# A change to a kernel

A Trainium2 kernel in raw Bass. Each change is traced through the code before it is run; then its result is given, and at the end why.

## The inputs

From the reference program:

~~~python
kernel_name = 'mk_gnn_resnorm_d1_gnn_r16_bf87d7'
_drawn_inputs = setup_inputs
def setup_inputs(seed: int=0):
    np.random.seed(seed)
    _w = jnp.asarray
    def _rec_inputs():
        import jax
        import jax.numpy as jnp
        _gk = jax.random.key(seed)
        x = 0.0002542 + 0.9999 * jax.random.normal(jax.random.fold_in(_gk, 1), (6250, 128), jnp.float32)
        src = jax.random.randint(jax.random.fold_in(_gk, 2), (100000,), 0, 6250, jnp.int32)
        dst = jnp.minimum((6250 * jax.random.uniform(jax.random.fold_in(_gk, 3), (100000,)) ** 2.0).astype(jnp.int32), 99999)
        _o = jnp.argsort(dst, stable=True)
        src = src[_o]
        dst = dst[_o]
        edge_type_4 = jax.random.randint(jax.random.fold_in(_gk, 12), (100000,), 0, 4, jnp.int32)
        return (x, src, dst, edge_type_4)
    x, src, dst, edge_type_4 = _rec_inputs()
    def _L0_gnn_setup():
        import jax, jax.numpy as jnp
        import numpy as np
        N_NODES = 6250
        N_EDGES = 40000
        D = 128
        N_REL = 4
        N_LAYERS = 3
        def _rgcn_conv(x, edge_index, edge_type, W, root, bias):
            src, dst = (edge_index[0], edge_index[1])
            x_src = x[src]
            out = x @ root + bias
            for r in range(N_REL):
                mask = (edge_type == r).astype(x.dtype)
                s = jax.ops.segment_sum(x_src * mask[:, None], dst, num_segments=N_NODES)
                c = jax.ops.segment_sum(mask, dst, num_segments=N_NODES)
                mean = s / jnp.maximum(c, 1.0)[:, None]
                out = out + mean @ W[r]
            return out
        key = jax.random.key(seed)
        k = jax.random.split(key, 6)
        edge_index = jax.random.randint(k[0], (2, N_EDGES), 0, N_NODES, dtype=jnp.int32)
        edge_type = jax.random.randint(k[1], (N_EDGES,), 0, N_REL, dtype=jnp.int32)
        x_init = jax.random.normal(k[2], (N_NODES, D), dtype=jnp.float32)
        scale = 1.0 / np.sqrt(D)
        weights = jax.random.normal(k[3], (N_LAYERS, N_REL, D, D), dtype=jnp.float32) * scale
        roots = jax.random.normal(k[4], (N_LAYERS, D, D), dtype=jnp.float32) * scale
        biases = jax.random.normal(k[5], (N_LAYERS, D), dtype=jnp.float32) * 0.01
        return {'edge_index': edge_index, 'edge_type': edge_type, 'x_init': x_init, 'weights': weights, 'roots': roots, 'biases': biases}
    _L0_gnn_all = _L0_gnn_setup()
    _L0_gnn_in = {k: v for k, v in _L0_gnn_all.items() if k in ('weights', 'roots', 'biases')}
    del _L0_gnn_all
    return {'x': x, 'src': src, 'dst': dst, 'edge_type_4': edge_type_4, 'L0_gnn_weights': _L0_gnn_in['weights'], 'L0_gnn_roots': _L0_gnn_in['roots'], 'L0_gnn_biases': _L0_gnn_in['biases']}
def setup_inputs(seed=0):
    import zlib
    import numpy as np
    out = dict(_drawn_inputs(seed))
    spreads = {}
    factors = {'L0_gnn_biases': 7.639}
    for name, (base, spread) in spreads.items():
        noise = np.random.default_rng([zlib.crc32(name.encode()), seed]).standard_normal(out[name].shape)
        drawn = base * np.exp(spread * noise) if base else spread * noise
        out[name] = jnp.asarray(drawn.astype(out[name].dtype))
    for name, factor in factors.items():
        out[name] = (out[name] * factor).astype(out[name].dtype)
    return out
~~~

## The kernel

This version passes the check below. Parts that the changes do not touch are left out, as marked.

~~~python
import itertools
import math
import numpy as np
import concourse.bass as bass
import concourse.mybir as mybir
from contextlib import ExitStack
F32 = mybir.dt.float32
I32 = mybir.dt.int32
U8 = mybir.dt.uint8
BF16 = mybir.dt.bfloat16
F16 = mybir.dt.float16
F32R = mybir.dt.float32r
# ... lines 13 to 15 left out
P = 128
D = 128
NR = 4
NL = 3
RW = 1024
FAR = 1000000
# ... lines 22 to 34 left out
class Plan:
    def __init__(self, N, E):
        self.N, self.E = N, E
        self.NP = NP = -(-E // RW)
# ... lines 39 to 80 left out
        assert self.straight.stop <= len(self.win)
# ... lines 82 to 87 left out
        assert P not in self.reaches
        self.KH = []
        self.most = np.full(2 * NP, 2.0 * FAR, np.float32)
# ... lines 91 to 114 left out
        assert self.W[0] <= self.D
# ... lines 116 to 132 left out
def schedule(pl, R, first, spare):
# ... lines 134 to 150 left out
        if it[0] in "BD":
# ... lines 152 to 154 left out
    for li in range(NL):
# ... lines 156 to 172 left out
        for w in range(pl.D, W):
            assert li
# ... lines 175 to 217 left out
        after = [min([c for c in range(1, W) if pl.need[pl.win[c][0]] > k], default=W) for k in late]
# ... lines 219 to 256 left out
        while True:
# ... lines 258 to 336 left out
            elif n < NS or dense:
# ... lines 338 to 342 left out
                elif not step_pool():
                    assert nx
# ... lines 345 to 353 left out
def rgcn_kernel(nc, x, src, dst, typ, weights, roots, biases, c_ident, c_iota, c_tri, c_col, c_need,
                c_most, c_odd, c_odd16, c_irep, out):
    N, E = x.shape[0], src.shape[0]
    pl = Plan(N, E)
    NP, NG, NT, NB, NSL, TH = pl.NP, pl.NG, pl.NT, pl.NB, pl.NSL, pl.TH
# ... lines 359 to 372 left out
    FULL = E // RW
    REST = E - FULL * RW
# ... lines 375 to 387 left out
    assert set(pl.stride[:pl.D]) == {pl.stride[0]}
# ... lines 389 to 397 left out
    NOX = 4
# ... lines 399 to 411 left out
        for n, it in enumerate(items):
# ... lines 413 to 448 left out
        last = [n for n, g in enumerate(pl.sparse[li]) if pl.need[g] <= k]
# ... lines 450 to 452 left out
        for it in items:
# ... lines 454 to 457 left out
        for it in items:
# ... lines 459 to 467 left out
    for li, it in ((li, it) for li, items in enumerate(layers) for it in items):
# ... lines 469 to 482 left out
    with ctx:
        sb = lambda name, shape, dt=F32: ctx.enter_context(nc.sbuf_tensor(name, shape, dt))
# ... lines 485 to 522 left out
        cfi = sb("cfi", [NP, 3, 2, 2], I32)
        cf4 = sb("cf4", [NR, 2, NP])
        delta, most_w, over_by = sb("delta", [P, W]), sb("most_w", [P, W]), sb("over_by", [P, W])
        flag_i = sb("flag_i", [1, 1], I32)
        flagf = sb("flagf", [1, 2])
        brow = sb("brow", [1, 2, NP], I32)
        idxc = sb("idxc", [P, NT4], I32)
# ... lines 530 to 534 left out
        wt = sb("wt", [P, NL, NR, D])
# ... lines 536 to 549 left out
        assert W - DN <= 3 * NR
        def weights_of(w):
            a = quarter(w)
            return cinvr[a:a + NR, w // 3, :] if w < DN else wt[a:a + NR, 0, (w - DN) // 3, :]
        cnt = sb("cnt", [NR, P])
        xidx = sb("xidx", [P, NXT], I32)
# ... lines 556 to 561 left out
        with nc.sbuf_tensor("V", [P, vsize], F32) as V:
# ... lines 563 to 567 left out
        blk, tmpi, tmp2 = (V[:, 4 * WB + i * TH:4 * WB + (i + 1) * TH].bitcast(I32) for i in range(3))
# ... lines 569 to 592 left out
        RX = RW + 2
        early = 10 * RX + (scn + 1) // 2
        room = early + P + 2 * (NP + 2)
        KX = [NR * pl.stride[w] for w in pl.straight]
        tail_at, OX = room + NB * P, max(KX) + 2
        with nc.sbuf_tensor("rows", [P, tail_at + NOX * OX], F32) as U:
            pass
        okx = [U[:, tail_at + b * OX:tail_at + (b + 1) * OX] for b in range(NOX)]
        xe = [flat(s, s + 1)[:, 0:k] for s, k in zip(XS, KX)]
        xn = U[:, room:room + NB * P].rearrange("p (k f) -> p k f", f=D)
        onesf = U[:, early:early + P]
        carry = U[0:2, early + P:early + P + 2 * (NP + 2)].rearrange("r (a c) -> r a c", a=2)
        row = lambda i, dt=F32: U[0:NP, i * RX:i * RX + RW].bitcast(dt)
        a_src, a_typ, a_idx, a_dstf, a_rel = row(0, I32), row(1, I32), row(3), row(4), row(5)
        a_dstx = U[0:NP, 2 * RX:3 * RX].bitcast(I32)
        a_dst = a_dstx[:, 1:RW + 1]
        odd, upper2, own, vB, vA = row(0, I32), row(1, I32), row(7), row(8), row(9)
        T0, T1, T2 = row(3), row(4), row(5)
        mine, high, low, a_w = row(5, I32), row(8, I32), row(9, I32), row(6)
        sc = U[:, 10 * RX:10 * RX + (scn + 1) // 2].bitcast(F16)
        m16 = U[:, 6 * RX:6 * RX + (scn + 1) // 2].bitcast(F16)
        mask0 = ring[:, 0:(scn + 1) // 2].bitcast(F16)
        brep = U[:, 3 * RX:3 * RX + (scn + 1) // 2].bitcast(F16)
        rep_of = lambda i: brep[:, 0:pl.span[i] * pl.parts[pl.phases[i][0]]].rearrange("p (b t) -> p b t", t=pl.span[i])
        xs = sb("xs", [P, 2, NB, D], F32R)
        with nc.sbuf_tensor("afull", [P, AF, PIECE, KD], F32R) as afull:
            pass
        gs = sb("gs", [P, 2, 2 * 2 * D], F32R)
        okb = sb("okb", [P, 6, NR * P + 2], F32R)
        over = 2 * 4 * D + 6 * (NR * P + 2)
        if over < AF * PIECE * KD:
            sb("afull_rest", [P, AF * PIECE * KD - over])
        over = max(over, AF * PIECE * KD)
        aring = sb("aring", [P, AS, CH, KD], F16)
        def counts(w, s):
            if small_counts[w]:
                return aring[:, s].rearrange("p i c -> p (i c)").bitcast(U8)[:, 0:CH * KD].rearrange("p (i c) -> p i c", c=KD)
            return aring[:, s]
        rest = tail_at + NOX * OX - (2 * NB * P + over + AS * CH * KD // 2)
        if rest > 0:
            sb("rest", [P, rest])
        psGR, psRB = ps("psGR", [P, 512]), ps("psRB", [P, 512])
        psG, psR = psGR[:, 0:P], psRB[:, 0:P]
        part = [psGR, psRB]
        psY = [ps("psY0", [P, 512]), ps("psY1", [P, 512])]
        psT = [ps("psT0", [P, 512]), ps("psT1", [P, 512])]
        psD, psB = ps("psD", [P, 512]), ps("psB", [P, 512])
        psC = [psD, psB]
        assert RW == 1024
        same = [psRB[0:NP, :], psB[0:NP, :]]
        xbank = [psT[v % 2] for v in range(len(pl.straight))]
        headed = -(-((scn + 1) // 2) // P)
        in_t = in_w + (NL - 1) * (NR + 1)
        ring_of = {j: headed + j - in_t for j in range(in_t, min(in_t + 4 * R - headed, NXT))}
        ring_of.update({j: j - in_t - (4 * R - headed) for j in range(in_t + 4 * R - headed, NXT)})
        def x_row(j):
            if j < in_s:
                return flat(XS[j // 4], XS[j // 4] + 1)[:, j % 4 * P:(j % 4 + 1) * P]
            if j < in_w:
                return V[:, vfree + (j - in_s) * P:vfree + (j - in_s + 1) * P]
            if j < in_t:
                l, r = divmod(j - in_w, NR + 1)
                return wt[:, 1 + l, r, :] if r < NR else rt[:, 1 + l, :]
            return ring[:, ring_of[j] * P:(ring_of[j] + 1) * P]
        tbank = lambda u: (psT + psY)[u % TB]
        banks_of = lambda li, w: psC[pl.second[li][w]]
        names = ("s_e0 s_e1 s_e2 s_k0 s_k1 s_c s_x0 s_x1 s_x2 s_b s_w0 s_w1 s_fill s_idx s_dst s_tot s_prod s_end s_car s_aw s_vio "
                 "s_tp s_tev s_fl s_small s_sm s_st s_xt s_pb s_pc s_pv s_pu "
                 "s_ym s_rm s_yev s_rev s_tA s_tV s_S s_pe s_acc s_fin s_sq s_sd s_no s_v2 s_v3 "
                 "s_mask s_copy s_rep s_bd s_oh s_dn s_fd s_fp s_wd s_mb s_xa s_cv tSP tPE tACT tDVE tPOOL gd gp s_xw s_n1 "
                 "s_bt s_ot s_oa s_oz s_bg s_gv s_ok s_bdn s_xi s_xk s_xz s_xo s_xpe s_xe s_xg").split()
        q = {n: sem(n) for n in names}
        s_ring = [sem(f"s_ring{i}") for i in range(R)]
        s_spare = [sem(f"s_spare{i}") for i in range(SPARE)]
        s_xr = [sem(f"s_xr{i}") for i in range(NXT // 4)]
        s_yd = [sem(f"s_yd{i}") for i in range(YS)]
        s_hd = [sem(f"s_hd{i}") for i in range(YS)]
        s_as = [sem(f"s_as{i}") for i in range(AS)]
        s_so = [sem(f"s_so{i}") for i in range(NS)]
        s_si = [sem(f"s_si{i}") for i in range(NS)]
        s_z = [sem(f"s_z{i}") for i in range(NZ)]
        s_xs = [sem(f"s_xs{i}") for i in range(YS)]
        block = ctx.enter_context(nc.Block())
        base_ap = brow[:].rearrange("a h p -> a (h p)")
        base_col = lambda g: (g % 2) * NP + g // 2
        dview = dst.rearrange("(a e) -> a e", a=1)
        nxt0, nxt1 = min(8, NB - 3), min(20, NB - 2)
        row_parts = lambda m: [(a, b) for a, b in ((0, m // 16 * 16), (m // 16 * 16, m)) if b > a]
        block_no = {n: k for (_, k), n in y_no.items()}
        store_inc = lambda n: 16 * len(row_parts(bw[block_no[n]]))
        stored = lambda n: sum(store_inc(m) for m in range(n % YS, n + 1, YS))
        rows_stored = lambda n: sum(store_inc(m) for m in range(n % YS, n + 1, YS) if m >= NB)
        def slot(n):
            return flat(n % NS, n % NS + 1)[:, 0:4 * (pl.reach[sgroups[n][1]] + 1)]
        def picks(n, i):
            c = pl.reach[sgroups[n][1]] + 1
            return slot(n)[:, i * c:(i + 1) * c]
        def sum_cols(e, li, it):
            bank, j, count = bank_of[li, it]
            if j == 0 and count:
                e.wait_ge(q["s_acc"], count)
            c = pl.reach[pl.sparse[li][it[1]]] if it[0] == "S" else pl.stride[it[1]]
            return part[bank][:, j * P:j * P + c]
        def t_free(e, u):
            if u >= TB:
                s, count = t_uses[u - TB]
                e.wait_ge(q[s], count)
        def store_y(e, li, k):
            n = y_no[li, k]
            e.wait_ge(q["s_yev"], n + 1)
            for a, b in row_parts(bw[k]):
                e.dma_start(Y[li % 2][NR * (P * k + a):NR * (P * k + b), :].rearrange("(n r) f -> n (r f)", r=NR),
                            yst[a:b, n % YS, 0:NR * D]).then_inc(s_yd[n % YS], 16)
        def store_h(e, li, k):
            n = y_no[li, k]
            e.wait_ge(q["s_rev"], n + 1)
            for a, b in row_parts(bw[k]):
                e.dma_start(h_dram[li][P * k + a:P * k + b, :], yst[a:b, n % YS, NR * D:(NR + 1) * D]
                            ).then_inc(s_hd[n % YS], 16)
        def y_stored(e, li):
            for s in range(YS):
                e.wait_ge(s_yd[s], sum(store_inc(n) for n in range(s, (li + 1) * NB, YS)))
        def h_stored(e, li):
            for s in range(YS):
                e.wait_ge(s_hd[s], sum(store_inc(n) for n in range(s, (li + 1) * NB, YS) if n >= NB))
        def a_view(w, k):
            ks = pl.chunks[k]
            return a_dram[w][:, ks[0] * KD:(ks[-1] + 1) * KD].rearrange("p (i c) -> p i c", c=KD)
        def load_rows(e, t, ap, s):
            e.dma_start(t[0:EVEN, :], ap[0:EVEN * RW].rearrange("(p j) -> p j", j=RW)).then_inc(s, 16)
        def load_tail(e, t, ap, s):
            if FULL > EVEN:
                e.dma_start(t[EVEN:FULL, :], ap[EVEN * RW:FULL * RW].rearrange("(p j) -> p j", j=RW)).then_inc(s, 16)
            if REST:
                e.dma_start(t[FULL:FULL + 1, 0:REST], ap[FULL * RW:E].rearrange("(a j) -> a j", a=1)).then_inc(s, 16)
# ... lines 728 to 740 stand in the diff
            e.dma_start(xn[:, nxt1:k, :], x[nxt1 * P:k * P, :].rearrange("(k p) f -> p k f", p=P)).then_inc(q["s_x2"], 16)
            e.dma_start(iota[:], c_iota).then_inc(q["s_k0"], 16)
            e.dma_start(odd_f[:], c_odd).then_inc(q["s_k0"], 16)
            e.dma_start(odd_h[:], c_odd16).then_inc(q["s_k0"], 16)
            e.dma_start(irep[:], c_irep).then_inc(q["s_k0"], 16)
            e.dma_start(tri, c_tri).then_inc(q["s_k0"], 16)
            e.dma_start(a_dstx[1:EVEN + 1, 0:1], rowcol[0:EVEN, RW - 1:RW]).then_inc(q["s_e2"], 16)
            e.dma_start(a_dstx[0:EVEN, RW + 1:RW + 2], rowcol[1:EVEN + 1, 0:1]).then_inc(q["s_e2"], 16)
            n2 = 2
            for p in range(EVEN + 1, NP):
                e.dma_start(a_dstx[p:p + 1, 0:1], dview[:, p * RW - 1:p * RW]).then_inc(q["s_e2"], 16)
                n2 += 1
            for p in range(EVEN, NP - 1):
                e.dma_start(a_dstx[p:p + 1, RW + 1:RW + 2], dview[:, (p + 1) * RW:(p + 1) * RW + 1]).then_inc(q["s_e2"], 16)
                n2 += 1
            assert n2 == N_E2
            for t, c in ((need_t, c_need), (most_t, c_most), (dumpc, c_col)):
                e.dma_start(t[:], c).then_inc(q["s_k1"], 16)
            for k in range(NB):
                store_y(e, 0, k)
            e.wait_ge(q["s_xpe"], in_t)
            e.dma_start(wt[:, 1:3].rearrange("i l r o -> i (l r) o"), weights[1:3].rearrange("l r i o -> i (l r) o")).then_inc(q["s_w1"], 16)
            e.dma_start(rt[:, 1:3], roots[1:3].rearrange("l i o -> i l o")).then_inc(q["s_w1"], 16)
            branch(e, "SP", sp_fast)
        N_E2 = 2 + (NP - 1 - EVEN) + (NP - 1 - EVEN)
        z_uses = {}
        def z_plan():
            total = [0] * NZ
            for b, ks in enumerate(lasts):
                parts = len(z_moves(ks))
                total[b % NZ] += 16 * parts
                load = total[b % NZ]
                total[b % NZ] += 16 * parts
                z_uses[b] = (load, total[b % NZ])
            return total
        def z_parts(ks):
            full = [k for k in ks if bw[k] == P]
            parts = [(0, len(full), P)] if full else []
            if len(full) < len(ks):
                parts.append((len(full), len(ks), bw[ks[-1]]))
            return parts
        def z_moves(ks):
            return [(a, c, r, s) for a, c, rr in z_parts(ks) for r, s in row_parts(rr)]
        def node_rows(t, k0, m, r, s):
            if (r, s) == (0, P):
                return t[P * k0:P * (k0 + m), :].rearrange("(k p) f -> p k f", p=P)
            return t[P * k0 + r:P * k0 + s, :].rearrange("(k p) f -> p k f", k=1)
        z_total = z_plan()
        def sp_fast(e):
            last_piece = {cc: piece_no[li, ("C", w, min(2 * k + 1, NPC - 1))] for (li, w, k), cc in chunk_no.items()}
            def load_chunk(li, w, k):
                cc = chunk_no[li, w, k]
                if cc >= AS:
                    e.wait_ge(q["s_cv"], last_piece[cc - AS] + 1)
                    e.wait_ge(s_as[cc % AS], 16 * (cc // AS))
                e.dma_start(counts(w, cc % AS)[:, 0:len(pl.chunks[k]), :], a_view(w, k)).then_inc(s_as[cc % AS], 16)
            def x_load(n):
                _, l, b = x_order[n]
                ks = list(range(4 * b, min(4 * b + 4, NB)))
# ... lines 800 to 886 left out
                        if f:
                            e.wait_ge(q["s_fp"], f)
                        e.dma_start(ms[:, 0:NR * pl.stride[w]], w_dram[w].rearrange("r c -> (r c)").partition_broadcast(P)).then_inc(q["s_mb"], 16)
                    elif it[0] == "C":
                        _, w, p = it
                        k = p // 2
                        cc = chunk_no[li, w, k]
                        if w in pl.built[li] and piece_no[li, it] == last_piece[cc]:
                            e.wait_ge(q["s_cv"], last_piece[cc] + 1)
                            e.dma_start(a_view(w, k), counts(w, cc % AS)[:, 0:len(pl.chunks[k]), :]).then_inc(s_as[cc % AS], 16)
                        while li and order and last_piece[chunk_no[li, 0, 0] + loaded - AS] <= piece_no[li, it] + TAHEAD:
                            load_chunk(li, *order.pop(0))
                            loaded += 1
                        chunks += 1
                    elif it[0] == "B":
                        chunks += 1
                    elif it[0] in "EL":
                        held, chunks = it, 0
                if held:
                    store(held)
            for s in range(NZ):
                e.wait_ge(s_z[s], z_total[s])
        def branch(e, name, fast):
            e.wait_ge(q["s_fl"], 1)
            v = e.value_load(flag_i[0:1, 0:1], min_val=0, max_val=8 * P)
            with e.If(v < 1):
                fast(e)
            with e.Else():
                general(e, name)
        place_of = lambda n: (n - SPARE + 2) % R
        spare_of = lambda n: n if n < SPARE else None
        taken_by = [max([j + 1 for j, t in ring_of.items() if t // 4 == i], default=0) for i in range(R)]
        ring_total = [0] * R
        ring_need = {}
        for n, (_, g) in enumerate(sgroups):
            if spare_of(n) is None:
                ring_total[place_of(n)] += 16 * len(tiles[g])
                ring_need[n] = ring_total[place_of(n)]
            else:
                ring_need[n] = 16 * len(tiles[g])
        AHEAD = min(FIRST, sbase[1])
        def landed(n):
            return s_ring[place_of(n)] if spare_of(n) is None else s_spare[spare_of(n)]
        def rows_at(n, i, m):
            s = spare_of(n)
            if s is None:
                at = place_of(n) * 512 + i * P
                return ring[0:m, at:at + P]
            return xn[0:m, 4 * s + i, :]
        def gather(e, n):
            li, g = sgroups[n]
            if n >= FIRST:
                e.wait_ge(q["s_pe"], n - R + 1)
            elif spare_of(n) is None and taken_by[place_of(n)]:
                e.wait_ge(q["s_xpe"], taken_by[place_of(n)])
            for i, t in enumerate(tiles[g]):
                m = rows_of[t]
                e.indirect_dma_start(rows_at(n, i, m), None, Y[li % 2],
                                     bass.IndirectOffsetOnAxis(ap=idxc[0:m, t:t + 1], axis=0)
# ... lines 946 to 958 stand in the diff
                    e.wait_ge(q["s_prod"], 1)
                e.indirect_dma_start(x_row(j), None, x, bass.IndirectOffsetOnAxis(ap=xidx[:, j:j + 1], axis=0)
                                     ).then_inc(s_xr[j // 4], 16)
            e.wait_ge(q["s_prod"], 1)
            y_stored(e, 0)
            for n in range(AHEAD):
                gather(e, n)
            branch(e, "POOL", pool_fast)
        def pool_fast(e):
            for n in range(AHEAD, NN):
                if n in sbase:
                    y_stored(e, sgroups[n][0])
                gather(e, n)
        def y_bank(li, k):
            if li == 0:
                return psY[k % 2]
            return tbank(t_of[li - 1, ("E", k)])
        def pe_block(e, li, k):
            n = y_no[li, k]
            h = B[:, P * k:P * k + bw[k]]
            if li == 0:
                e.wait_ge(q["s_tA"], k // 4 + 1)
            else:
                e.wait_ge(q["s_xt"], n - NB + 1)
            if li:
                t_free(e, t_of[li - 1, ("E", k)])
            elif n >= 2:
                e.wait_ge(q["s_yev"], n - 1)
            e.matmul(y_bank(li, k)[0:bw[k], :], h, wt[:, li].rearrange("i r o -> i (r o)"),
                     start=True, stop=True).then_inc(q["s_ym"], 1)
        def pe_rows(e, li, k):
            n = y_no[li, k]
            h = B[:, P * k:P * k + bw[k]]
            e.wait_ge(q["s_rev"], n)
            e.transpose(psY[1][0:bw[k], P:P + D], h, ident[:])
            e.matmul(psY[1][:, 0:bw[k]], rt[:, li, :], h, start=True, stop=True).then_inc(q["s_rm"], 1)
        def pe_roots(e):
            e.wait_ge(q["s_yev"], NB)
            for b in range(NX):
                ks = list(range(4 * b, min(4 * b + 4, NB)))
                if b >= 2:
                    e.wait_ge(q["s_rev"], 4 * (b - 1))
                for k in ks:
                    o = (k % 4) * P
                    last = e.matmul(psY[b % 2][:, o:o + bw[k]], rt[:, 0, :], B[:, P * k:P * k + bw[k]], start=True, stop=True)
                last.then_inc(q["s_rm"], len(ks))
        def pe_cols(e, a, ready):
            e.wait_ge(q[ready[0]], ready[1])
            for qd in range(8):
                last = e.transpose(psC[qd // 4][:, (qd % 4) * NP:(qd % 4 + 1) * NP], a[:, P * qd:P * (qd + 1)],
                                   ident[0:NP, 0:NP])
            last.then_inc(q["s_tp"], 1)
        small = [0]
        def pe_small(e, *products):
            e.wait_ge(q["s_sm"], small[0])
            for o, a, b in products:
                last = e.matmul(o, a, b, start=True, stop=True)
            small[0] += 1
            last.then_inc(q["s_small"], 1)
        def pe_rank(e, i):
            w0, w1 = pl.phases[i][0], pl.phases[i][-1] + 1
            n = (w1 - w0) * pl.parts[w0]
            t = tot[:, pl.at[w0]:pl.at[w0] + n]
            e.wait_ge(q["s_tot"], i + 1)
            if i == 0:
                e.wait_ge(q["s_k0"], 80)
            bases = [(psGR[:, 400 + w:401 + w], onesf[0:1, :], dstc[0:1, 4 * g:4 * g + 1])
                     for w, g in enumerate(starts)] if i == 0 else []
            pe_small(e, *bases, (psGR[:, 0:n], upper, t), (psGR[:, 256:256 + n], onesf, t))
        def pe_places(e, i):
            w0, w1 = pl.phases[i][0], pl.phases[i][-1]
            n = 4 * (pl.win[w1][1] - pl.win[w0][0])
            e.wait_ge(q["s_prod"], i + 1)
            e.wait_ge(q["s_sm"], small[0])
            m = pl.parts[w0]
            for b in range(m):
                last = e.matmul(psGR[:, 0:n], ident16[:], sc[:, b * n:(b + 1) * n], start=(b == 0), stop=(b == m - 1))
            small[0] += 1
            last.then_inc(q["s_small"], 1)
        def tensor_engine(e):
# ... lines 1039 to 1045 stand in the diff
                    e.wait_ge(q["s_x2"], 16 * (1 + len(row_parts(N % P))))
                if b >= 2:
                    e.wait_ge(q["s_tA"], b - 1)
                for k in range(4 * b, min(4 * b + 4, NB)):
# ... lines 1050 to 1056 stand in the diff
            for k in range(NB):
                if k % 4 == 0 and k:
# ... lines 1059 to 1066 stand in the diff
                if k == min(4, NB - 1):
                    e.wait_ge(q["s_tev"], 2)
                    pe_cols(e, a_rel, ("s_dst", 1))
                if k == min(21, NB - 1):
                    pe_rank(e, 0)
                if k == min(37, NB - 1):
                    e.wait_ge(q["s_tev"], 3)
                    e.wait_ge(q["s_end"], 1)
                    for d in range(2):
                        for w in range(2):
                            last = e.transpose(psD[0:2, (2 * d + w) * NP:(2 * d + w + 1) * NP], ends[:, d, w, :], ident[0:NP, 0:NP])
                    last.then_inc(q["s_tp"], 1)
            pe_places(e, 0)
            e.wait_ge(q["s_car"], 1)
            for d in range(2):
                c = carry[:, d, 0:NP] if d == 0 else carry[:, d, 1:NP + 1]
                last = e.transpose(psD[0:NP, 400 + 2 * d:402 + 2 * d], c, ident[0:2, 0:2])
            last.then_inc(q["s_tp"], 1)
            pe_roots(e)
            e.wait_ge(q["s_aw"], 1)
            for h in range(2):
                e.transpose(psC[h][0:NR, 4 * NP:5 * NP], cfirst[:, h, :], ident[0:NP, 0:NP])
            pe_cols(e, a_w, ("s_aw", 1))
            assert NPH == 4
            pe_straight(e, 0, 3)
            pe_rank(e, 1)
            pe_straight(e, 3, 17)
            pe_places(e, 1)
            pe_straight(e, 17, 20)
            pe_rank(e, 2)
            pe_straight(e, 20, 21)
            pe_places(e, 2)
            pe_straight(e, 21, 24)
            pe_turned(e, 0)
            pe_rank(e, 3)
            pe_straight(e, 24, 37)
            pe_places(e, 3)
            pe_straight(e, 37, 41)
            pe_turned(e, 1)
            pe_straight(e, 41, 45)
            e.wait_ge(q["s_vio"], 1)
            pe_small(e, (psGR[0:1, 410:411], viol[:, 3:4], onesf[:, 0:1]),
                     *[(psGR[0:1, h * NP:(h + 1) * NP], chk[:, 5 + h:6 + h], ident[0:NP, 0:NP]) for h in range(2)])
            pe_straight(e, 45, NXT)
            pe_turned(e, 2)
            branch(e, "PE", pe_fast)
        def pe_straight(e, a, b):
            for j in range(a, b):
                v = xwin[j]
                first = j == (xends[v - 1] if v else 0)
                if first and v == 0:
                    e.wait_ge(q["s_tA"], NX)
                if first and v > 1:
                    e.wait_ge(q["s_xe"], v - 1)
                if j % 4 == 0:
                    e.wait_ge(s_xr[j // 4], 64)
                e.wait_ge(q["s_xo"], j + 1)
                e.matmul(xbank[v][:, 0:KX[v]], x_row(j), okx[j % NOX][:, 0:KX[v]], start=first, stop=(j == xends[v] - 1)
                         ).then_inc(q["s_xpe"], 1)
        def pe_turned(e, v):
            e.wait_ge(q["s_xe"], v + 1)
            for r in range(NR):
                c = pl.stride[pl.straight[v]]
                last = e.matmul(psRB[:, v * P:v * P + c], wt[:, 0, r, :], xe[v][:, r * c:(r + 1) * c], start=(r == 0), stop=(r == NR - 1))
            last.then_inc(q["s_xg"], 1)
        def pe_fast(e):
            e.wait_ge(q["s_tev"], 4)
            e.wait_ge(q["s_sm"], 1 + 2 * len(pl.phases))
            e.wait_ge(q["s_w1"], 32)
            e.wait_ge(q["s_rev"], NB)
            for li, items in enumerate(layers):
                for pos, it in enumerate(items):
# ... lines 1139 to 1169 left out
                    elif it[0] == "G":
# ... lines 1171 to 1173 left out
                        for r in range(NR):
                            c = pl.stride[it[1]]
                            last = e.matmul(o, wt[:, li, r, :], ms[:, r * c:(r + 1) * c], start=(r == 0), stop=(r == NR - 1))
# ... lines 1177 to 1246 left out
            e.wait_ge(q["s_fd"], f_no[li, ("F", last[-1])] + 1 if last else wbase[li])
        def pe_spread(e, li, it):
            _, w, k = it
            u = t_of[li, it]
            e.wait_ge(q["s_n1"], w + 1)
            t_free(e, u)
            for j, b in enumerate(pl.quads[k]):
                o = pl.slot0[w] + b
                last = e.matmul(tbank(u)[:, j * P:(j + 1) * P], recr[:, o:o + 1].to_broadcast([P, P]), ident16[:],
                                start=True, stop=True)
            last.then_inc(q["s_bt"], 1)
        def pe_pick(e, li, it):
            _, w, k = it
            u, n = t_of[li, it], quad_no[li, w, k // 2]
            t_free(e, u)
            s, count = made[li, w, k // 2]
            e.wait_ge(q[s], count)
            for j, b in enumerate(pl.duos[k]):
                o = (b % 4) * P
                blocks = [i for i in (2 * b, 2 * b + 1) if i < NB]
                for i in blocks:
                    m = bw[i]
                    last = e.matmul(tbank(u)[:, j * 2 * D:(j + 1) * 2 * D], oT[0:m, n % 2, i % 2, o:o + P], xs[0:m, :, i, :],
                                    start=(i == blocks[0]), stop=(i == blocks[-1]))
            last.then_inc(q["s_bg"], 1)
        def pe_sums(e, li, it):
            _, w, k = it
            n, c = duo_no[li, w, k], NR * pl.stride[w]
            if k == 0:
                bank_free(e, li, w)
            e.wait_ge(q["s_gv"], n + 1)
            e.wait_ge(q["s_ok"], n + 1)
            for j, b in enumerate(pl.duos[k]):
                for s in range(2):
                    o = (2 * j + s) * D
                    last = e.matmul(banks_of(li, w)[:, 0:c], gs[:, n % 2, o:o + D], okb[:, n % 3 * 2 + j, 0:c],
                                    start=(b == 0 and s == 0), stop=(b == NKB - 1 and s == 1))
            last.then_inc(q["s_bdn"], 1)
        def act_out(e, li, k):
            n = y_no[li, k]
            e.wait_ge(q["s_ym"], n + 1)
            if n >= YS:
                e.wait_ge(s_yd[n % YS], stored(n - YS))
            if n - YS >= NB:
                e.wait_ge(s_hd[n % YS], rows_stored(n - YS))
            if li and n % NB == 0:
                e.wait_ge(q["s_xw"], NX * li)
            e.activation(yst[0:bw[k], n % YS, 0:NR * D], y_bank(li, k)[0:bw[k], :], ACT.Copy).then_inc(q["s_yev"], 1)
        def act_rows(e, li, k):
            n = y_no[li, k]
            e.wait_ge(q["s_rm"], n + 1)
            e.activation(yst[0:bw[k], n % YS, NR * D:(NR + 1) * D], psY[1][0:bw[k], P:P + D], ACT.Copy)
            e.activation(B[:, P * k:P * k + bw[k]], psY[1][:, 0:bw[k]], ACT.Identity,
                         bias=bt[:, li:li + 1]).then_inc(q["s_rev"], 1)
        layouts = [(pl.span[i], pl.parts[p[0]]) for i, p in enumerate(pl.phases)]
        fresh = [i for i in range(2, len(layouts)) if layouts[i] != layouts[i - 1]]
        def slot_free(e, n):
            if n > 1:
                last = [v for (l, w, k), v in duo_no.items() if quad_no[l, w, k // 2] == n - 2][-1]
# ... lines 1306 to 1313 stand in the diff
            e.wait_ge(q["s_c"], 16)
            e.activation(sd[:, 0:1], ident[:, 0:1], ACT.Copy)
            def cp(b):
                e.wait_ge(q["s_st"], b + 1)
                n = min(4 * P, N - 4 * P * b)
                e.activation(B[:, 4 * P * b:4 * P * b + n], psT[b % 2][:, 0:n], ACT.Copy).then_inc(q["s_tA"], 1)
            cp(0)
            for k in range(NB):
                if k % 4 == 0 and k // 4 + 1 < NX:
                    cp(k // 4 + 1)
                act_out(e, 0, k)
            e.wait_ge(q["s_b"], 16)
            for b in range(NX):
                n = min(4 * P, N - 4 * P * b)
                e.wait_ge(q["s_rm"], min(4 * b + 4, NB))
                e.activation(B[:, 4 * P * b:4 * P * b + n], psY[b % 2][:, 0:n], ACT.Identity,
                             bias=bt[:, 0:1]).then_inc(q["s_rev"], min(4, NB - 4 * b))
            def repeated(i):
                if i > 1:
                    e.wait_ge(q["s_tot"], i)
                m = pl.parts[pl.phases[i][0]]
                e.activation(rep_of(i), iota[:, 0:m].unsqueeze(2).to_broadcast([P, m, pl.span[i]]), ACT.Copy).then_inc(q["s_rep"], 1)
            def copied(i):
                n = pl.span[i] * pl.parts[pl.phases[i][0]]
                e.wait_ge(q["s_small"], 2 * i)
                e.wait_ge(q["s_mask"], i)
                e.activation(sc[:, 0:n], m16[:, 0:n], ACT.Copy).then_inc(q["s_copy"], 1)
            def x_apart(j):
                if j >= NOX:
                    e.wait_ge(q["s_xpe"], j - NOX + 1)
                k = KX[xwin[j]]
                e.activation(run3(okx[j % NOX][:, 0:k + 1]), keys_of[k // NR], ACT.Abs, bias=nkey[:, j:j + 1]).then_inc(q["s_xz"], 1)
            def x_ones(a, b):
                x_apart(a)
                for j in range(a, b):
                    if j + 1 < b:
                        x_apart(j + 1)
                    e.wait_ge(q["s_xz"], j + 1)
                    o = okx[j % NOX][:, 0:KX[xwin[j]]]
                    e.activation(o, o, ACT.Relu, bias=wc[:, XT[j]:XT[j] + 1], scale=nwc[:, j:j + 1]).then_inc(q["s_xo"], 1)
            def x_out(v):
                e.wait_ge(q["s_xpe"], xends[v])
                e.activation(xe[v], xbank[v][:, 0:KX[v]], ACT.Copy).then_inc(q["s_xe"], 1)
            assert fresh == [2, 3] and len(pl.phases) == 4
            e.wait_ge(q["s_aw"], 1)
            repeated(1)
            e.wait_ge(q["s_xk"], 1)
            x_ones(0, 2)
            copied(1)
            x_ones(2, 5)
            repeated(2)
            x_ones(5, 21)
            copied(2)
            x_out(0)
            repeated(3)
            x_ones(21, 24)
            copied(3)
            x_ones(24, 36)
            x_out(1)
            x_ones(36, NXT)
            x_out(2)
            branch(e, "ACT", act_fast)
        def act_fast(e):
# ... lines 1377 to 1398 left out
            for li, items in enumerate(layers):
# ... lines 1400 to 1423 left out
                for pos, it in enumerate(items):
# ... lines 1425 to 1462 left out
                    elif it[0] == "C" and it[1] in pl.built[li]:
# ... lines 1464 to 1466 left out
                        if n == 0:
                            e.wait_ge(q["s_vio"], 1)
# ... lines 1469 to 1481 left out
        def x_parts(e, it):
# ... lines 1483 to 1489 left out
            else:
                e.wait_ge(q["s_vio"], 1)
# ... lines 1492 to 1495 left out
        def vector_engine(e):
# ... lines 1497 to 1523 left out
            e.wait_ge(q["s_e0"], 2 * N_ROW)
            link(e.scalar_tensor_tensor(a_idx, a_src, float(NR), a_typ, ALU.mult, ALU.add))
            e.sem_inc(q["s_idx"], 1)
            e.wait_ge(q["s_e1"], N_ROW)
            e.tensor_copy(a_dstf, a_dst)
            link(e.tensor_copy(chk[:, 5:7], a_dst.rearrange("p (h j) -> p h j", h=2)[:, :, 0]))
            tail = FULL // 32 * 32
            for h in range(2):
                o = 512 * h
                last = e.tensor_scalar(a_rel[:, o:o + 512], a_dst[:, o:o + 512], chk[:, 5 + h:6 + h], None, ALU.subtract)
            link(last)
            for h in range(2):
                o = 512 * h
                last = e.scalar_tensor_tensor(a_rel[tail:NP, o:o + 512], a_dst[tail:NP, o:o + 512], float(FAR),
                                              a_rel[tail:NP, o:o + 512], ALU.is_lt, ALU.mult)
            link(last)
            e.sem_inc(q["s_dst"], 1)
# ... lines 1541 to 1549 left out
            def rank_counts(i):
# ... lines 1551 to 1572 left out
                e.sem_inc(q["s_tot"], 1)
            def rank_scan(i):
# ... lines 1575 to 1601 left out
                e.sem_inc(q["s_prod"], 1)
# ... lines 1603 to 1636 left out
            e.wait_ge(q["s_c"], 16)
            e.tensor_copy(ident16[:], ident[:])
            e.wait_ge(q["s_k0"], 80)
# ... lines 1640 to 1642 left out
            e.wait_ge(q["s_e2"], 16 * N_E2)
            e.tensor_scalar(odd, a_typ, 1, None, ALU.bitwise_and)
            H = RW // 2
            for h in range(2):
                e.tensor_tensor(same[h], a_dstx[:, h * H:h * H + H], a_dstx[:, h * H + 1:h * H + H + 1], ALU.is_equal)
            link(e.tensor_tensor(chk[:, 7:8], a_dstx[:, RW:RW + 1], a_dstx[:, RW + 1:RW + 2], ALU.is_equal))
            link(e.tensor_scalar(own, odd, float(UNIT - 1), 1.0, ALU.mult, ALU.add))
            link(e.tensor_scalar(upper2, a_typ, 2.0, None, ALU.is_ge))
            link(e.tensor_tensor(vB, own, upper2, ALU.mult))
            link(e.tensor_tensor(vA, own, vB, ALU.subtract))
            def forth(o, v, first):
                link(e.tensor_tensor_scan(o[:, 0:H], same[0], v[:, 0:H], first, ALU.mult, ALU.add))
                return e.tensor_tensor_scan(o[:, H:RW], same[1], v[:, H:RW], o[:, H - 1:H], ALU.mult, ALU.add)
            def back(o, v, first):
                m = RW - 1
                if first is None:
                    link(e.tensor_copy(o[:, m:RW], v[:, m:RW]))
                else:
                    link(e.scalar_tensor_tensor(o[:, m:RW], first, chk[:, 7:8], v[:, m:RW], ALU.mult, ALU.add))
                link(e.tensor_tensor_scan(o[:, H - 1:m][:, ::-1], same[1][:, ::-1], v[:, H - 1:m][:, ::-1], o[:, m:RW],
# ... lines 1663 to 1671 left out
            for h, v in enumerate((vA, vB)):
                forth(T0, v, 0.0)
                link(back(T1, v, None))
                e.tensor_copy(ends[:, 0, 1, h:h + 1], T0[:, RW - 1:RW])
                link(e.tensor_copy(ends[:, 1, 1, h:h + 1], T1[:, 0:1]))
            e.sem_inc(q["s_end"], 1)
# ... lines 1678 to 1686 left out
            e.sem_inc(q["s_car"], 1)
# ... lines 1688 to 1708 left out
            e.sem_inc(q["s_aw"], 1)
# ... lines 1710 to 1726 left out
            e.wait_ge(q["s_k1"], 48)
            link(e.tensor_reduce(viol[:, 2:3], tot, AX.X, ALU.max))
            link(e.tensor_scalar(viol[:, 2:3], viol[:, 2:3], 0.0, None, ALU.is_gt))
            link(e.tensor_tensor(vA, a_dstx[:, 0:RW], a_dst, ALU.subtract))
# ... lines 1731 to 1740 left out
            e.sem_inc(q["s_vio"], 1)
# ... lines 1742 to 1958 left out
        def loop(n, body):
# ... lines 1960 to 1965 left out
            assert inner[0][0] == "DVE"
            step("DVE", lambda e, i: e.memset(g_junk, 0.0))
        g_idx, g_sidx = (cinvr[:, 0, 8 + c:9 + c].bitcast(I32) for c in range(2))
# ... lines 1969 to 2014 left out
        def general_steps():
            acc3 = acc_dram.rearrange("(k p) f -> p k f", p=P)
            big = U[:, 0:NB * P].rearrange("p (k f) -> p k f", f=D)
            dve(lambda e, i: e.memset(U[:, 0:NB * P], 0.0))
            step("SP", lambda e, i: e.dma_start(cnt_dram.rearrange("(p c) a -> p (c a)", p=P), U[:, 0:NC]), True)
            dve(lambda e, i: e.tensor_scalar(U[:, NB * P:NB * P + NT4].bitcast(I32), idxc[:], NR - 1, None, ALU.bitwise_and))
            dve(lambda e, i: e.scalar_tensor_tensor(keyc[:], dstc[:], float(NR), U[:, NB * P:NB * P + NT4].bitcast(I32), ALU.mult, ALU.add))
            loop(NT, count_tile)
            loop(NT, weigh_tile)
            for li in range(NL):
                dve(lambda e, i: e.memset(U[:, 0:NB * P], 0.0))
# ... lines 2026 to 2029 left out
                for k in range(NB):
                    w = bw[k]
                    blk = B[:, P * k:P * k + w]
                    step("PE", lambda e, i, k=k, w=w: e.transpose(psT[0][:, 0:w], U[0:w, P * k:P * k + P], ident[0:w, 0:w]))
                    dve(lambda e, i, blk=blk, w=w: e.tensor_tensor(blk, blk, psT[0][:, 0:w], ALU.add))
                    if li < 2:
                        ln = li + 1
                        dve(lambda e, i, blk=blk: e.tensor_scalar(blk, blk, 0.0, None, ALU.max))
                        step("PE", lambda e, i, blk=blk, w=w, ln=ln: e.matmul(
                            psY[0][0:w, :], blk, wt[:, ln].rearrange("i r o -> i (r o)"), start=True, stop=True))
# ... lines 2040 to 2059 left out
        def general(e, name):
# ... lines 2061 to 2090 left out
            if name == "DVE":
                e.wait_ge(q["s_tev"], 4)
                e.wait_ge(q["s_w1"], 32)
# ... lines 2094 to 2107 left out
_INS = ["x", "src", "dst", "edge_type_4", "L0_gnn_weights", "L0_gnn_roots", "L0_gnn_biases"]
def kernel(**inputs):
# ... lines 2110 to 2114 left out
    given.update(constants(given["x"].shape[0], given["src"].shape[0]))
# ... lines 2116 to 2122 left out
~~~

## The check

Each version is built for the chip and then run in the instruction-level simulator with its race detector on. The run must end, and the outputs must be finite and agree with the reference within bounds. A version can fail by a data race, a semaphore race, a deadlock, NaN or inf, wrong values, a read of memory that it has not written, or a refusal by the build. The simulator fills memory that was never written with NaN and refuses most reads of bytes that still belong to an earlier tile. The race detector takes semaphore waits and drains, with what follows from them, as order. Queue order serves between TensorE's matmuls and transposes, except in the row-tile case below; on another engine it does not order a compute instruction's write after an earlier compute instruction's read, whatever the distance. It also counts as data races, when nothing orders them, two engines on one PSUM bank and 32-partition quadrant, reads included; two matmuls from different row tiles of one tiling mode into one bank and quadrant; and two Pool instructions in which different Q7 cores both read or both write the same 16 partitions, the cores being counted from each operand's start partition. A wait on an engine's compute instruction covers its earlier compute instructions. Most reads of SBUF or PSUM bytes last written under another tensor's name are refused, padding included.

## Change 1, to the kernel above

~~~diff
--- before.py
+++ after.py
@@ -728,13 +728,15 @@
         N_ROW = 16 * (1 + (FULL > EVEN) + (REST > 0))
         rowcol = dst[0:FULL * RW].rearrange("(p j) -> p j", j=RW)
         def sync_engine(e):
-            load_rows(e, a_dst, dst, q["s_e1"])
             load_rows(e, a_src, src, q["s_e0"])
             load_rows(e, a_typ, typ, q["s_e0"])
             e.wait_ge(q["s_fill"], 1)
+            load_tail(e, a_src, src, q["s_e0"])
+            e.wait_ge(q["s_fill"], 2)
+            load_tail(e, a_typ, typ, q["s_e0"])
+            load_rows(e, a_dst, dst, q["s_e1"])
+            e.wait_ge(q["s_fill"], 3)
             load_tail(e, a_dst, dst, q["s_e1"])
-            load_tail(e, a_src, src, q["s_e0"])
-            load_tail(e, a_typ, typ, q["s_e0"])
             k = N // P
             for a, b in row_parts(N - k * P):
                 e.dma_start(xn[a:b, k, :], x[k * P + a:k * P + b, :]).then_inc(q["s_x2"], 16)
@@ -946,13 +948,13 @@
                                      ).then_inc(landed(n), 16)
         def gpsimd_engine(e):
             tail = FULL // 32 * 32
-            e.memset(U[tail:NP, 0:RW].bitcast(I32), 0)
-            e.memset(U[tail:NP, RX:RX + RW].bitcast(I32), 0)
-            last = e.memset(a_dstx[tail:NP, :], FAR)
+            e.memset(U[tail:NP, REST:RW].bitcast(I32), 0).then_inc(q["s_fill"], 1)
+            e.memset(U[tail:NP, RX + REST:RX + RW].bitcast(I32), 0).then_inc(q["s_fill"], 1)
+            last = e.memset(a_dstx[tail:NP, REST:RW + 2], FAR)
             if tail:
                 last = e.memset(a_dstx[0:1, 0:1], -1)
             last.then_inc(q["s_fill"], 1)
-            e.wait_ge(q["s_fill"], 1)
+            e.wait_ge(q["s_fill"], 3)
             e.wait_ge(q["s_xi"], 1)
             for j in range(NXT):
                 if ring_of.get(j, headed) < headed:
@@ -1039,7 +1041,8 @@
             def xt(b):
                 if b == 0:
                     e.wait_ge(q["s_c"], 16)
-                    e.wait_ge(q["s_x0"], 16)
+                if b < 2:
+                    e.wait_ge(q["s_x0"], 16 * (b + 1))
                 if b == nxt0 // 4:
                     e.wait_ge(q["s_x1"], 16)
                 if b == nxt1 // 4:
@@ -1050,7 +1053,9 @@
                     o = (k % 4) * P
                     last = e.transpose(psT[b % 2][:, o:o + bw[k]], xn[0:bw[k], k, :], ident[0:bw[k], 0:bw[k]])
                 last.then_inc(q["s_st"], 1)
+            assert nxt0 == 8
             xt(0)
+            pe_cols(e, a_idx, ("s_idx", 1))
             xt(1)
             e.wait_ge(q["s_w0"], 32)
             NPH = len(pl.phases)
@@ -1059,8 +1064,6 @@
                     if k // 4 + 1 < NX:
                         xt(k // 4 + 1)
                 pe_block(e, 0, k)
-                if k == 0:
-                    pe_cols(e, a_idx, ("s_idx", 1))
                 if k == min(2, NB - 1):
                     e.wait_ge(q["s_tev"], 1)
                     pe_cols(e, a_dstf, ("s_dst", 1))
@@ -1306,8 +1309,10 @@
                 e.wait_ge(q["s_bg"], last + 1)
         def scalar_engine(e):
             e.dma_start(ident[:], c_ident).then_inc(q["s_c"], 16)
-            e.dma_start(xn[:, 0:nxt0, :], x[0:nxt0 * P, :].rearrange("(k p) f -> p k f", p=P)).then_inc(q["s_x0"], 16)
-            e.dma_start(wt[:, 0], weights[0].rearrange("r i o -> i r o")).then_inc(q["s_w0"], 16)
+            for a, b in ((0, 4), (4, nxt0)):
+                e.dma_start(xn[:, a:b, :], x[a * P:b * P, :].rearrange("(k p) f -> p k f", p=P)).then_inc(q["s_x0"], 16)
+                if a == 0:
+                    e.dma_start(wt[:, 0], weights[0].rearrange("r i o -> i r o")).then_inc(q["s_w0"], 16)
             e.dma_start(rt[:, 0], roots[0]).then_inc(q["s_w0"], 16)
             e.dma_start(bt[:], biases.rearrange("l o -> o l")).then_inc(q["s_b"], 16)
             e.dma_start(xn[:, nxt0:nxt1, :], x[nxt0 * P:nxt1 * P, :].rearrange("(k p) f -> p k f", p=P)).then_inc(q["s_x1"], 16)
~~~

### Trace

1. The hunks, in the diff's order.
   - `sync_engine`: the order of the edge loads and three `s_fill` waits (1, 2, 3). It touches `a_src`, `a_typ`, `a_dst`, `s_e0`, `s_e1`.
   - `gpsimd_engine`: the memsets shrink to columns from `REST`, and `s_fill` counts to 3 instead of 1.
   - `xt`: `s_x0` is waited at `16 * (b + 1)` for b = 0 and 1.
   - Around `xt(0)`: an assert on `nxt0` before it, and `pe_cols(e, a_idx, ...)` moves to right after it (banks `psD`, `psB`, semaphores `s_idx`, `s_tp`).
   - The block loop: the old `pe_cols` call at k == 0 is removed.
   - `scalar_engine`: the first load of `xn` becomes two DMAs, both on `s_x0`, with the `wt[:, 0]` load between them.

2. Numbers. E = 100000 gives FULL = 97, REST = 100000 - 99328 = 672, NP = 98 and `tail` = 97 // 32 * 32 = 96. N = 6250 gives NB = 49, `nxt0` = min(8, 46) = 8, `nxt1` = 20. The definition of `EVEN` is left out. `rowcol[1:EVEN + 1, 0:1]` needs EVEN <= 96.

3. Are the bytes of `a_src` and `a_typ` still all written? The memset covers rows 96 and 97, columns 672 to 1023. `load_tail` writes rows EVEN to 96 over all 1024 columns, and row 97 over columns 0 to 671. Row 96's memset part is overwritten by a DMA issued after `s_fill` 1 (`a_src`) or 2 (`a_typ`). Row 97 is 672 loaded columns plus 352 zeros, so nothing is left unwritten. Since EVEN <= 96, `load_rows`, which is issued before the wait, touches no row at or past 96.

4. The same for `a_dstx`, where `a_dst` column j is `a_dstx` column j + 1. The memset covers columns 672 to 1025 of rows 96 and 97. Row 97's load writes columns 1 to 672, so column 672 is written twice; `e.wait_ge(q["s_fill"], 3)` stands before `load_tail(e, a_dst, ...)`, and the load comes second.
   Column 0 of rows 96 and 97 is no longer filled. `a_dstx[1:EVEN + 1, 0:1]` and the loop `range(EVEN + 1, NP)` together write rows 1 to 97 of column 0, and the memset of -1 writes row 0. Column 1025 is written by DMA for rows 0 to 96, and row 97 keeps FAR. The edge DMAs are issued after the `s_fill` 3 wait too, so row 96's FAR at column 1025 is overwritten in order.

5. Can the `s_fill` waits of 1 and 2 be met by the wrong increment? All three increments come from one engine's memsets in program order, and a wait on an engine's compute instruction covers its earlier compute instructions. The last increment hangs on the -1 memset, after the FAR memset. The Pool memsets starting at 96 span two partitions, core 0's share, and the one at partition 0 touches another partition. No two Pool cores meet. The Pool's own wait is raised to 3, so its later work still follows all the fills.

6. Do the readers on the Vector engine still follow the fills? `e.wait_ge(q["s_e0"], 2 * N_ROW)` is 96, the full sum of six loads of 16, and SP issued the tails after the fill waits. `s_e1` is waited at 48, also the full sum, after `s_fill` 3. Both waits therefore name every increment on their semaphore, whatever the landing order.

7. The moved `pe_cols`. It needs `s_idx`, which needs `s_e0` 96, SP's loads and Pool's first two memsets. The printed lines of that chain contain no wait on TensorE. Vector lines 1497 to 1523 are left out and no guess is made about them. The transposes read `ident`, for which `xt(0)` waited `s_c` 16. They write `psD` and `psB`, while `xt` writes `psT`. `s_tp` still gets its first increment from `a_idx`, and the `a_dstf` call still waits `s_tev` 1. There is no bank clash with ScalarE's `cp(0)`, which reads `psT[0]`.

8. The split load. ScalarE issues, without any wait between them:
   - `xn[:, 0:4, :]` with `.then_inc(q["s_x0"], 16)`;
   - `wt[:, 0]` on `s_w0`;
   - `xn[:, 4:8, :]` with `.then_inc(q["s_x0"], 16)`.
   The trips of `for a, b in ((0, 4), (4, nxt0))` end there. TensorE in `xt(0)` executes `e.wait_ge(q["s_x0"], 16)` and then transposes `xn[:, 0..3]`.

9. Is the value 16 reached only by the first DMA? Each DMA has 128 partitions on the SBUF side. The Trainium skill's DMA page says that the 16 counts up to 16 engines finishing independently, that completion is not FIFO per issuing engine, and that two DMAs in flight sharing one semaphore let a wait pass before the earlier one has fully landed. For example, 12 engines of the first load and 4 of the second give 16. At that moment four engines' share of blocks 0 to 3 has not landed.

10. Does another wait order the second DMA behind the first? For the increments of the second to be excluded at the wait for 16, ScalarE would have to wait on the first load before issuing it. The only thing between is `wt[:, 0]`, a DMA issue and not a wait. `s_c` at 16 concerns `ident`, a different DMA. So nothing closes it. The same page asks for one semaphore per in-flight slot, and says that the ordering a kernel author has is the completion semaphore.

11. Do other semaphores in this kernel share DMAs in the same way? `s_w0` is waited at 32, the total of its two loads. `s_xr` is waited at 64 for four, `s_k0` at 80 for five, and `s_x2` at the full sum. The blocks on `s_x1` have a semaphore of their own. The `s_x0` wait at 16 is a partial one with a second increment already in flight, unlike these.

12. The wait in `xt(1)` is 32, the total on `s_x0`, so blocks 4 to 7 are safe. `xt(2)` waits `s_x1`, as `nxt0 // 4` = 2. The assert `nxt0 == 8` holds. Removing the call from k == 0 removes only its `s_idx` wait, which moved with it; later DVE work goes through `s_tev`.

13. Weighing. The memset narrowing and the reordered loads close. The fault is the wait for `s_x0` >= 16 in `xt(0)`: increments of two unordered DMAs can meet it. This follows from the program on every schedule, because the second issue is never ordered after the wait. The unprotected read of `xn[:, 0:4]` by the transposes is a consequence of the same wait, so a data race ranks second. The forecast is a semaphore race, met at the start of TensorE's program. The remaining doubt is whether the detector treats DMAs of one issuing queue as finishing in order.

Verdict before the run: it fails with a semaphore race (chance of passing: 12 in 100).

### Result

The version failed with a semaphore race.

~~~text
SemaphoreRace: PE (I-8047) waits for semaphore $106 s_x0 >= 16, which can be met by Activation (I-20378) (incremented it to 16) and also by Activation (I-20380) (incremented it to 32): on hardware the wait may pass after either.
~~~

## Trying a fix

Steps 8 to 10 found this: PE's `s_x0` >= 16 in `xt(0)` is met by Activation I-20378 (to 16) or I-20380 (to 32), the two unordered `xn` loads. The second needs another semaphore; `s_w0`, already waited directly after `xt(1)`, can count it: 3 * 16 = 48.

~~~diff
--- before.py
+++ after.py
@@ -1042,6 +1042,5 @@
                 if b == 0:
                     e.wait_ge(q["s_c"], 16)
-                if b < 2:
-                    e.wait_ge(q["s_x0"], 16 * (b + 1))
+                    e.wait_ge(q["s_x0"], 16)
                 if b == nxt0 // 4:
                     e.wait_ge(q["s_x1"], 16)
@@ -1057,6 +1056,6 @@
             xt(0)
             pe_cols(e, a_idx, ("s_idx", 1))
+            e.wait_ge(q["s_w0"], 48)
             xt(1)
-            e.wait_ge(q["s_w0"], 32)
             NPH = len(pl.phases)
             for k in range(NB):
@@ -1310,6 +1309,6 @@
         def scalar_engine(e):
             e.dma_start(ident[:], c_ident).then_inc(q["s_c"], 16)
-            for a, b in ((0, 4), (4, nxt0)):
-                e.dma_start(xn[:, a:b, :], x[a * P:b * P, :].rearrange("(k p) f -> p k f", p=P)).then_inc(q["s_x0"], 16)
+            for a, b, s in ((0, 4, "s_x0"), (4, nxt0, "s_w0")):
+                e.dma_start(xn[:, a:b, :], x[a * P:b * P, :].rearrange("(k p) f -> p k f", p=P)).then_inc(q[s], 16)
                 if a == 0:
                     e.dma_start(wt[:, 0], weights[0].rearrange("r i o -> i r o")).then_inc(q["s_w0"], 16)
~~~

`s_x0` now has one increment of 16, so the wait in `xt(0)` names the first load alone. `s_w0` collects `wt[:, 0]`, blocks 4 to 7 and `rt[:, 0]`; its wait for the full 48 stands before `xt(1)`, and the issuing engine needs nothing from TensorE first. The new risk is a left-out wait on `s_w0` at 32, which could race. A fault hidden behind the moved `pe_cols` is a smaller doubt. A pass is likely. Chance of passing: 88 in 100.

The patched version passed the check.

The run confirms that `s_x0` with one increment and `s_w0` counted to 48 pass the check; the patched version was not run on a chip. The patch cures the fault. It gives up one overlap: the transposes of blocks 4 to 7 now also wait for `wt[:, 0]` and `rt[:, 0]`, although the old wait for `s_w0` at 32, before the first `pe_block`, covered both anyway; that `pe_block` itself reads only `wt[:, 0]`. Another semaphore was one way and not the only one: a wait for 32 in `xt(0)` would also name every increment on `s_x0`, but it would hold the first transposes for both loads. The forecast's left-out `s_w0` wait was a doubt only; the run raised nothing there.

## Why change 1 failed

The deciding rule stands in the Trainium skill's DMA page: a DMA's 16 counts engines that finish independently, so with two DMAs in flight on one semaphore the second can supply part of the first 16. Before the change one DMA loaded blocks 0 to 7, and the wait was its whole count. A chip would be exposed too: the same page reports stale partitions on trn2 from such sharing. That harm was not run here.

The trace in hindsight. The forecast was right. Steps 8 to 10 decided it.

Step 10 is too strict where it says that ScalarE would have to wait on the first load: a wait on something that TensorE signals after its own wait for `s_x0` would exclude the second load's increments too. ScalarE has neither wait, so the finding stands.

Step 7 left Vector lines 1497 to 1523 open, and step 2 left `EVEN` open; the patched version keeps both hunks and passes, so the check raises nothing there. Step 13's doubt, whether DMAs of one issuing queue count as finishing in order, is settled for these two loads: the checker does not take their increments on `s_x0` as ordered.

To carry over. When one DMA is split into two on the same semaphore and a reader waits for the first part's count, check that the second is issued only after that wait or after the first has landed, or count it on another semaphore that is waited for in full, or let the reader wait for the sum of both.
